# A change to a kernel

A Trainium2 kernel in raw Bass. Each change is traced through the code before it is run; then its result is given, and at the end why.

## The inputs

From the reference program:

~~~python
kernel_name = 'mk_hybrid_d1_jaxref_r8_6e7c26'
~~~

The reference program's inputs, by name, type and shape:

~~~text
L0_attn_a_x: float32 [32, 256, 128]
L0_attn_a_Wq: float32 [128, 128]
L0_attn_a_bq: float32 [128]
L0_attn_a_Wk: float32 [128, 128]
L0_attn_a_bk: float32 [128]
L0_attn_a_Wv: float32 [128, 128]
L0_attn_a_bv: float32 [128]
L0_attn_a_Wo: float32 [128, 128]
L0_attn_a_bo: float32 [128]
L0_attn_b_w_q: float32 [128, 128]
L0_attn_b_s_q: float32 []
L0_attn_b_b_q: float32 [128]
L0_attn_b_w_k: float32 [128, 128]
L0_attn_b_s_k: float32 []
L0_attn_b_b_k: float32 [128]
L0_attn_b_w_v: float32 [128, 128]
L0_attn_b_s_v: float32 []
L0_attn_b_b_v: float32 [128]
L0_attn_b_w_o: float32 [128, 128]
L0_attn_b_s_o: float32 []
L0_attn_b_b_o: float32 [128]
L0_ffn_W: float32 [128, 128]
L0_ffn_b: float32 [128]
L0_ffn_lora_down: float32 [4, 100]
L0_ffn_lora_up: float32 [50, 4]
L0_ffn_down_aux: float32 [100, 128]
L0_ffn_up_aux: float32 [128, 50]
~~~

## The kernel

This version passes the check below. Parts that the changes do not touch are left out, as marked.

~~~python
import concourse.bass as bass
from concourse import mybir
from contextlib import ExitStack
TURNS, HALF = 64, 32
T, C, H, D = 256, 128, 16, 8
TT = T // 128
TERMS = [(0, 0), (0, 1), (0, 2), (1, 0), (1, 1), (2, 0)]
TERM_RUNS = [(0, 3), (1, 2), (2, 1)]
KMAX = 72
# ... lines 10 to 18 stand in the diff
    def __init__(self, c, i=None):
        self.c, self.i = c, i
    def has(self, off):
        return 0 <= self.c + off < TURNS
    def second(self, off):
        return self.c + off >= HALF
    def ring(self, off, size):
        return (self.c + off) % size
    def lin(self, per, off, extra=0):
        base = per * (self.c + off) + extra
        return base if self.i is None else self.i * (UNROLL * per) + base
def reach(eng, sem, n, per, off, extra=0):
    if per * (n.c + off) + extra > 0:
        eng.wait_ge(sem, n.lin(per, off, extra))
def reach_all(eng, n, *targets):
    values = [(sem, n.lin(per, off, extra)) for sem, per, off, extra in targets if per * (n.c + off) + extra > 0]
    if n.i is not None:
        values = [(sem, eng.to_reg(value)) for sem, value in values]
    for sem, value in values:
        eng.wait_ge(sem, value)
def steps(eng, body):
    for first, count, looped in SEGMENTS:
        if looped:
            with eng.Fori(0, count // UNROLL) as i:
# ... lines 43 to 47 left out
PACKS = {
    "pack_first": [("ident", 128, 128), ("wqT0", 128, 128), ("wkT0", 128, 128), ("cols0", 128, 3), ("cols1", 128, 3),
                   ("lo_downT", 100, 4), ("aux_down", 100, 128), ("lo_upT", 4, 50), ("aux_upT", 50, 128),
                   ("wfT", 128, 128)],
    "pack_second": [("cos_t", 128, 512), ("sin_t", 128, 512), ("wqT1", 128, 128), ("wkT1", 128, 128)]
                   + [(f"{w}{a}{r}", 128, 128) for a in range(2)
                      for w, r in (("wvT", ""), ("woT", ""), ("woP", 0), ("woP", 1))],
    "pack_rows": [("bo0", 128, 128), ("bo1", 128, 128), ("bf", 128, 128), ("scal", 128, 4)],
}
def build(nc, io, out):
    F32, BF16 = mybir.dt.float32, mybir.dt.bfloat16
    ALU, ACT, AX = mybir.AluOpType, mybir.ActivationFunctionType, mybir.AxisListType.X
    ctx = ExitStack()
    with ctx:
        def sb(name, shape, dt=F32):
            return ctx.enter_context(nc.sbuf_tensor(name, shape, dt))
        def sem(name):
            return ctx.enter_context(nc.semaphore(name))
        mid = nc.dram_tensor("mid", [HALF, T, C], F32, kind="Internal").ap()
        parts_dram = nc.dram_tensor("parts_dram", [2, 3, 2, 128, T], BF16, kind="Internal").ap()
        rsum_dram = nc.dram_tensor("rsum_dram", [128, 32], F32, kind="Internal").ap()
        packed = {}
        for name, fields in PACKS.items():
            tile = sb(name, [128, sum(width for _, _, width in fields)])
            at = 0
            for field, rows, width in fields:
                packed[field] = tile[0:rows, at:at + width]
                at += width
            packed[name] = tile[:, :]
        ident, wfT = packed["ident"], packed["wfT"]
        cos_t, sin_t = (packed[f].rearrange("p (w t) -> p w t", w=2) for f in ("cos_t", "sin_t"))
        wqT, wkT, wvT, woT, cols, bo_rows = ([packed[f"{f}{a}"] for a in range(2)]
                                             for f in ("wqT", "wkT", "wvT", "woT", "cols", "bo"))
        woP = [[packed[f"woP{a}{r}"] for r in range(2)] for a in range(2)]
        bf_rows, scal = packed["bf"], packed["scal"]
        lo_downT, aux_down, lo_upT, aux_upT = (packed[f] for f in ("lo_downT", "aux_down", "lo_upT", "aux_upT"))
        bv_rep = sb("bv_rep", [128, 2, 128])
        lo1 = sb("lo1", [4, 128])
        lo2 = sb("lo2", [50, 128])
        half_neg = sb("half_neg", [128, TT])
        xa = sb("xa", [128, 2, 2, TT, C])
        xr = sb("xr", [128, 2, 2, TT, C])
        x2 = sb("x2", [128, 2, 2, TT, C])
        xn = sb("xn", [128, TT, C])
        xnT = sb("xnT", [128, 4, T])
# ... lines 93 to 99 stand in the diff
        ks = sb("ks", [KALL + 22, 4, H, T], BF16)
        mx = sb("mx", [128, 2, TT, H])
        mrow = sb("mrow", [H, 2, 2, T], BF16)
        vpad = sb("vpad", [128, 2, TT, 2, 8, 32])
        pt = sb("pt", [128, 4, 4, TT, T])
        o_sb = sb("o_sb", [128, 2, 2, T])
        rs = sb("rs", [128, 32])
        rinv = sb("rinv", [128, 32])
        rb = sb("rb", [128, 2, T])
        ctxn = sb("ctxn", [128, 2, T])
        xb = sb("xb", [128, TT, C])
        x1 = sb("x1", [128, TT, C])
        x1b = sb("x1b", [128, TT, C])
        x1n = sb("x1n", [128, TT, C])
        x1nT = sb("x1nT", [128, T])
        st1 = sb("st1", [128, TT, 6])
        mv1 = sb("mv1", [128, TT, 2])
        ve1 = sb("ve1", [128, TT])
        rstd1 = sb("rstd1", [128, TT])
        st2 = sb("st2", [128, TT, 6])
        mv2 = sb("mv2", [128, TT, 2])
        ve2 = sb("ve2", [128, TT])
        rstd2 = sb("rstd2", [128, TT])
# ... lines 123 to 130 stand in the diff
        xr_in = sem("xr_in")
        x2_out = sem("x2_out")
        parts_out = sem("parts_out")
        stacks_in = sem("stacks_in")
        mrows_in = sem("mrows_in")
        rsum_in = sem("rsum_in")
        rinv_out = sem("rinv_out")
        rb_in = sem("rb_in")
        aggr1, aggr2 = sem("aggr1"), sem("aggr2")
        stats1, ve1_ok, rstd1_ok, xn_ok = sem("stats1"), sem("ve1_ok"), sem("rstd1_ok"), sem("xn_ok")
        xnT_ps, xnT_ok = sem("xnT_ps"), sem("xnT_ok")
        qk_ps, qk_ok, rope_a, rope_ok = sem("qk_ps"), sem("qk_ok"), sem("rope_a"), sem("rope_ok")
        part1_ok, part2_ok, rest_ok, parts_ok = sem("part1_ok"), sem("part2_ok"), sem("rest_ok"), sem("parts_ok")
        v_ps, v_ok = sem("v_ps"), sem("v_ok")
        mx_ps = sem("mx_ps")
        mx_ok = sem("mx_ok")
        mrow_ps, mrow1_ok, mrow2_ok = sem("mrow_ps"), sem("mrow1_ok"), sem("mrow2_ok")
        st_ps = sem("st_ps")
        exp_ok = sem("exp_ok")
        pv_ps = sem("pv_ps")
        o_ok, rinv_ok, norm_ok = sem("o_ok"), sem("rinv_ok"), sem("norm_ok")
        y_ps, xb_ok, x1_ok, x1b_ok = sem("y_ps"), sem("xb_ok"), sem("x1_ok"), sem("x1b_ok")
# ... lines 153 to 158 stand in the diff
        def pair_of(tensor, n, off):
            view = tensor.rearrange("(g two) (i p) c -> p g two i c", two=2, p=128)
            base = (n.c + off) // 2 % (HALF // 2)
            if n.i is None:
                return view[:, base]
            return view[:, bass.ds(n.i * (UNROLL // 2) + base, 1)].rearrange("p g two i c -> p (g two) i c")
        @block.sync
        def _(sp):
            sp.dma_start(xa[:, 0], pair_of(io["x"], Step(FIRST), -FIRST)).then_inc(xa_in, 16)
            sp.dma_start(packed["pack_first"], io["pack_first"]).then_inc(consts_in, 16)
            sp.dma_start(packed["pack_rows"], io["pack_rows"].partition_broadcast(128)).then_inc(consts_in, 16)
            rows = KALL - 48
            for stack, value in ((qs, 0), (ks, 1)):
                sp.dma_start(stack[48:KALL], io["fill"][value].partition_broadcast(rows)
                             .unsqueeze(1).broadcast_to((rows, 4, H * T))).then_inc(fill_in, 16)
            sp.dma_start(packed["pack_second"], io["pack_second"]).then_inc(consts_in, 16)
            def load_x(n, off, to, done):
                sp.dma_start(to[:, (n.c + off) // 2 % 2], pair_of(mid if n.second(off) else io["x"], n, off)
# ... lines 177 to 195 stand in the diff
                if load_xa:
                    waits += [(xa_in, 8, 5, 0), (xn_ok, 1, 3, 0)]
                    if n.second(5):
                        waits += [(x2_out, 8, 7 - HALF, 0)]
                if load_xr:
                    waits += [(xr_in, 8, -1, 0), (xb_ok, 1, -3, 0)]
                reach_all(sp, n, *waits)
                if n.has(1):
                    for i in range(2):
                        sp.dma_start(qs[KMAX + i:KMAX + i + 1, n.ring(1, 4)], mrow[:, n.ring(1, 2), i]
                                     ).then_inc(mrows_in, 16)
                if load_xa:
                    load_x(n, 5, xa, xa_in)
                if load_xr:
                    load_x(n, -1, xr, xr_in)
                waits = []
# ... lines 212 to 226 stand in the diff
                    reach_all(sp, n, (rinv_out, 16, 0, 0), (norm_ok, 1, -1, 0))
                    back = rsum_dram.rearrange("(i j c) n -> i j (c n)", i=2, j=4)
# ... lines 229 to 238 stand in the diff
        def _(pool):
            fixed = [(half_neg[:, :], -0.5), (vpad[:, :, :, :, :, :], 0.0)]
            fixed += [(vpad[:, ring, s, i, :, 16 + i:32:2], 1.0)
                      for i in range(2) for ring in range(2) for s in range(TT)]
            assert len(fixed) == N_FIXED
            for done, (place, value) in enumerate(fixed):
                nc.gpsimd.memset(place, value).then_inc(setup_pool, 1)
# ... lines 246 to 251 stand in the diff
                    nc.gpsimd.tensor_tensor(ctxn[:, :, :], o_sb[:, n.ring(-2, 2)], rb[:, :, :], ALU.mult
                                            ).then_inc(norm_ok, 1)
                    if n.c % 2 == 0:
                        reach(pool, xr_in, n, 8, 0)
                    reach(pool, x1_ok, n, 1, -2)
# ... lines 257 to 291 stand in the diff
            act.wait_ge(consts_in, N_CONST)
# ... lines 293 to 372 stand in the diff
                    last = nc.vector.bn_stats(stat[:, i, :], x[:, i, :])
                last.then_inc(done, 1)
            def variance(stat, mv, ve, n, off, stats_sem, aggr_sem, ve_sem):
                for i in range(TT):
                    last = nc.vector.bn_aggr(mv[:, i, :], stat[:, i, :])
# ... lines 378 to 467 stand in the diff
            pe.wait_ge(setup_pool, N_FIXED)
            def key_major_scores(n, h):
                if h == 0:
                    reach(pe, mrows_in, n, 32, 1)
                reach(pe, exp_ok, n, 16, 0, ST_BEFORE[h] + 1)
                r = n.ring(0, 4)
                for s in range(TT):
                    last = mm(ps_st[:, ST_BANK[h], s], ks[0:KALL, r, h, s * 128:s * 128 + 128],
                              qs[0:KALL, r, h, :], start=True, stop=True)
                last.then_inc(st_ps, 1)
            def token_major_scores(n, h):
                if h == 0:
                    reach(pe, stacks_in, n, 96, 3)
                r = n.ring(2, 4)
                reach(pe, mx_ok, n, 16, 2, h - 1)
                for i in range(TT):
                    last = mm(ps_mx[:, h % 2, i], qs[0:KMAX, r, h, i * 128:i * 128 + 128],
                              ks[0:KMAX, r, h, :], start=True, stop=True)
                last.then_inc(mx_ps, 1)
            def times_v(n, off, u, s):
                i, r = u % 2, u // 2
                if s == 0:
                    reach(pe, exp_ok, n, 16, off, 4 * u + 4)
                    if u == 0:
                        reach(pe, v_ok, n, 1, off + 1)
                        reach(pe, o_ok, n, 1, off)
                for j in range(4):
                    last = mm(ps_pv[32 * j:32 * j + 32, r], vpad[:, n.ring(off, 2), s, i, r * 4 + j, :],
# ... lines 496 to 568 stand in the diff
                        times_v(n, 0, (k - 2) // 2, k % 2)
                    if k < 2 and n.has(-1):
                        times_v(n, -1, 3, k)
            steps(pe, step)
def kernel(**inputs):
    import numpy as np
    import concourse.bacc as bacc
    from concourse.bass_utils import run_bass_kernel_spmd
    g = {k: np.asarray(v) for k, v in inputs.items()}
    a, b, f = "L0_attn_a_", "L0_attn_b_", "L0_ffn_"
    names = [(a + "Wq", a + "Wk", a + "Wv", a + "Wo", a + "bq", a + "bk", a + "bv", a + "bo"),
             (b + "w_q", b + "w_k", b + "w_v", b + "w_o", b + "b_q", b + "b_k", b + "b_v", b + "b_o")]
    qk_order = np.array([8 * h + d for d in range(8) for h in range(16)])
    head = lambda i, r, j: 4 * (2 * r + i) + j
# ... lines 583 to 585 left out
    cos_t = np.repeat(np.cos(angle), 16, axis=0)
    sin_t = np.repeat(np.sin(angle), 16, axis=0)
    cos_t = np.concatenate([cos_t, cos_t]).astype(np.float32)
    sin_t = np.concatenate([-sin_t, sin_t]).astype(np.float32)
    fields = {
        "ident": np.eye(128, dtype=np.float32),
        "cos_t": np.concatenate([cos_t, cos_t], axis=1), "sin_t": np.concatenate([sin_t, sin_t], axis=1),
        "wfT": g[f + "W"].T, "lo_downT": g[f + "lora_down"].T, "aux_down": g[f + "down_aux"],
        "lo_upT": g[f + "lora_up"].T, "aux_upT": g[f + "up_aux"].T, "bf": g[f + "b"],
        "scal": np.stack([g[b + "s_q"], g[b + "s_k"], g[b + "s_v"], g[b + "s_o"]]).reshape(4),
    }
    for n, (wq, wk, wv, wo, bq, bk, bv, bo) in enumerate(names):
        fields[f"wqT{n}"] = g[wq][qk_order].T
        fields[f"wkT{n}"] = g[wk][qk_order].T
        fields[f"wvT{n}"] = g[wv][v_order].T
        fields[f"woT{n}"] = g[wo].T
        fields[f"cols{n}"] = np.stack([g[bq][qk_order], g[bk][qk_order], g[bv]], axis=1)
        fields[f"bo{n}"] = g[bo]
        for r in range(2):
            padded = np.zeros((128, 128), np.float32)
            for i in range(2):
                for j in range(4):
                    padded[32 * j + i:32 * j + 16:2] = g[wo].T[8 * head(i, r, j):8 * head(i, r, j) + 8]
            fields[f"woP{n}{r}"] = padded
    arrays = {"x": g[a + "x"],
              "fill": np.stack([np.zeros(H * T), np.ones(H * T)]).astype(mybir.dt.np(mybir.dt.bfloat16))}
    for name, pack in PACKS.items():
        if name == "pack_rows":
            arrays[name] = np.concatenate([fields[field] for field, _, _ in pack])
            continue
        tile = np.zeros((128, sum(width for _, _, width in pack)), np.float32)
        at = 0
        for field, rows, width in pack:
            tile[0:rows, at:at + width] = fields[field]
            at += width
# ... lines 621 to 629 left out
~~~

## The check

Each version is built for the chip and then run in the instruction-level simulator with its race detector on. The run must end, and the outputs must be finite and agree with the reference within bounds. A version can fail by a data race, a semaphore race, a deadlock, NaN or inf, wrong values, a read of memory that it has not written, or a refusal by the build. The simulator fills memory that was never written with NaN and refuses most reads of bytes that still belong to an earlier tile. The race detector takes semaphore waits and drains, with what follows from them, as order. Queue order serves between TensorE's matmuls and transposes, except in the row-tile case below; on another engine it does not order a compute instruction's write after an earlier compute instruction's read, whatever the distance. It also counts as data races, when nothing orders them, two engines on one PSUM bank and 32-partition quadrant, reads included; two matmuls from different row tiles of one tiling mode into one bank and quadrant; and two Pool instructions in which different Q7 cores both read or both write the same 16 partitions, the cores being counted from each operand's start partition. A wait on an engine's compute instruction covers its earlier compute instructions. Most reads of SBUF or PSUM bytes last written under another tensor's name are refused, padding included.

## Change 1, to the kernel above

~~~diff
--- before.py
+++ after.py
@@ -10,9 +10,10 @@
 KALL = 74
 SLOTS = H // 2
 LN_EPS = 1e-5
-FIRST, LAST = -5, TURNS + 2
+FIRST, LAST = -5, TURNS + 3
 UNROLL = 4
-SEGMENTS = [(FIRST, 12, False), (7, 20, True), (27, 8, False), (35, 24, True), (59, 8, False)]
+SEGMENTS = [(FIRST, 12, False), (7, 20, True), (27, 12, False), (39, 20, True), (59, 9, False)]
+assert SEGMENTS[-1][0] + SEGMENTS[-1][1] - 1 == LAST
 ST_BANK = [0, 1, 2] * 5 + [1]
 ST_BEFORE = [max(j for j in range(-H, h) if ST_BANK[j % H] == ST_BANK[h]) for h in range(H)]
 class Step:
@@ -93,7 +94,7 @@
         qk_raw = sb("qk_raw", [128, 2, T])
         qk_swap = sb("qk_swap", [128, 2, T])
         qk_cos = sb("qk_cos", [128, 2, T])
-        qk = sb("qk", [128, 2, T])
+        qk = sb("qk", [128, 2, 2, T])
         rest = sb("rest", [128, 2, T])
         part = sb("part", [128, 3, 2, T], BF16)
         qs = sb("qs", [KALL + 22, 4, H, T], BF16)
@@ -123,8 +124,7 @@
         ps_st = ctx.enter_context(nc.psum_tensor("ps_st", [128, 3, TT, T], F32))
         ps_mx = ctx.enter_context(nc.psum_tensor("ps_mx", [128, 2, TT, T], F32))
         ps_pv = ctx.enter_context(nc.psum_tensor("ps_pv", [128, 2, T], F32))
-        ps_a = ctx.enter_context(nc.psum_tensor("ps_a", [128, 512], F32))
-        ps_b = ctx.enter_context(nc.psum_tensor("ps_b", [128, 512], F32))
+        ps_small = ctx.enter_context(nc.psum_tensor("ps_small", [128, 2, 512], F32))
         consts_in, fill_in = sem("consts_in"), sem("fill_in")
         setup_pe, setup_dve, setup_pool = sem("setup_pe"), sem("setup_dve"), sem("setup_pool")
         xa_in = sem("xa_in")
@@ -153,6 +153,17 @@
         stats2, ve2_ok, rstd2_ok, x1n_ok = sem("stats2"), sem("ve2_ok"), sem("rstd2_ok"), sem("x1n_ok")
         x1nT_ps, x1nT_ok = sem("x1nT_ps"), sem("x1nT_ok")
         z_ps, x2_ok = sem("z_ps"), sem("x2_ok")
+        SMALL = {"xnT": (4, xnT_ok), "mrow": (1, mrow2_ok), "qk": (4, qk_ok), "x1nT": (-3, x1nT_ok),
+                 "y": (-2, x1_ok), "v": (1, v_ok), "z": (-3, x2_ok)}
+        ORDER = list(SMALL)
+        def small(n, name, later=0):
+            return ps_small[:, (n.c - later + ORDER.index(name)) % 2]
+        def small_bank_free(eng, n, name):
+            for at in range(ORDER.index(name) - 2, -3 * len(ORDER), -2):
+                off, reader = SMALL[ORDER[at % len(ORDER)]]
+                off += at // len(ORDER)
+                if n.has(off):
+                    return reach(eng, reader, n, 1, off + 1)
         block = ctx.enter_context(nc.Block())
         N_CONST = 16 * len(PACKS)
         N_FIXED = 10
@@ -177,19 +188,7 @@
                              ).then_inc(done, 16)
             def step(n):
                 load_xa, load_xr = n.c % 2 and n.has(5) and n.c > FIRST, n.c % 2 and n.has(-1)
-                store = n.c % 2 == 0 and n.has(-3)
-                if n.has(3):
-                    reach_all(sp, n,
-                              (stacks_in, 96, 3, 0),
-                              (parts_out, 16, 4, 0),
-                              (st_ps, 16, 0, 0))
-                    src = parts_dram[n.ring(3, 2)].rearrange("s w (d h) t -> s w d (h t)", d=D)
-                    row = 0
-                    for a, many in TERM_RUNS:
-                        q_src = src[a:a + 1, 0].broadcast_to((many, D, H * T))
-                        sp.dma_start(qs[row:row + many * D, n.ring(3, 4)], q_src).then_inc(stacks_in, 16)
-                        sp.dma_start(ks[row:row + many * D, n.ring(3, 4)], src[0:many, 1]).then_inc(stacks_in, 16)
-                        row += many * D
+                store = n.c % 2 and n.has(-4)
                 waits = []
                 if n.has(1):
                     waits += [(mrows_in, 32, 1, 0), (mrow1_ok, 1, 2, 0), (mrow2_ok, 1, 2, 0)]
@@ -212,15 +211,29 @@
                 if n.has(-1):
                     waits += [(rsum_in, 32, -1, 0), (o_ok, 1, 0, 0), (rinv_ok, 1, -1, 0)]
                 if store:
-                    waits += [(x2_out, 8, -4, 0), (x2_ok, 1, -2, 0)]
+                    waits += [(x2_out, 8, -5, 0), (x2_ok, 1, -3, 0)]
                 reach_all(sp, n, *waits)
                 if n.has(-1):
                     for i in range(2):
                         sp.dma_start(rs[64 * i:64 * i + 64, :], o_sb[16 + i:128:32, n.ring(-1, 2)]
                                      ).then_inc(rsum_in, 16)
                 if store:
-                    sp.dma_start(pair_of(out if n.second(-3) else mid, n, -4), x2[:, (n.c - 4) // 2 % 2]
+                    sp.dma_start(pair_of(out if n.second(-4) else mid, n, -5), x2[:, (n.c - 5) // 2 % 2]
                                  ).then_inc(x2_out, 16)
+                if n.has(3):
+                    reach_all(sp, n, (parts_ok, 1, 4, 0), (stacks_in, 96, 3, 0))
+                    sp.dma_start(parts_dram[n.ring(3, 2)].rearrange("s w p t -> p (s w) t"),
+                                 part[:, :, :, :].rearrange("p s w t -> p (s w) t")).then_inc(parts_out, 16)
+                    reach_all(sp, n,
+                              (parts_out, 16, 4, 0),
+                              (st_ps, 16, 0, 0))
+                    src = parts_dram[n.ring(3, 2)].rearrange("s w (d h) t -> s w d (h t)", d=D)
+                    row = 0
+                    for a, many in TERM_RUNS:
+                        q_src = src[a:a + 1, 0].broadcast_to((many, D, H * T))
+                        sp.dma_start(qs[row:row + many * D, n.ring(3, 4)], q_src).then_inc(stacks_in, 16)
+                        sp.dma_start(ks[row:row + many * D, n.ring(3, 4)], src[0:many, 1]).then_inc(stacks_in, 16)
+                        row += many * D
                 if n.has(-1):
                     reach_all(sp, n, (rinv_ok, 1, 0, 0), (rb_in, 32, -1, 0))
                     sp.dma_start(rsum_dram, rinv[:, :]).then_inc(rinv_out, 16)
@@ -229,10 +242,6 @@
                     for i in range(2):
                         sp.dma_start(rb[i:128:2], back[i].unsqueeze(1).broadcast_to((4, 16, 512))
                                      ).then_inc(rb_in, 16)
-                if n.has(4):
-                    reach_all(sp, n, (parts_ok, 1, 5, 0), (stacks_in, 96, 3, 0))
-                    sp.dma_start(parts_dram[n.ring(4, 2)].rearrange("s w p t -> p (s w) t"),
-                                 part[:, :, :, :].rearrange("p s w t -> p (s w) t")).then_inc(parts_out, 16)
             steps(sp, step)
             sp.wait_ge(x2_out, 8 * TURNS)
         @block.gpsimd
@@ -246,6 +255,16 @@
                 pool.wait_ge(setup_pool, done + 1)
             pool.wait_ge(setup_dve, 5)
             def step(n):
+                if n.has(-3):
+                    reach(pool, ve2_ok, n, 1, -2)
+                    nc.gpsimd.tensor_tensor(rstd2[:, :], ve2[:, :], half_neg[:, :], ALU.pow).then_inc(rstd2_ok, 1)
+                if n.has(3):
+                    now = qk[:, n.ring(3, 2)]
+                    reach(pool, part1_ok, n, 1, 4)
+                    nc.gpsimd.tensor_tensor(part[:, 1], now, part[:, 0], ALU.subtract)
+                    nc.gpsimd.tensor_tensor(rest[:, :, :], now, part[:, 0], ALU.subtract).then_inc(rest_ok, 1)
+                    reach(pool, rest_ok, n, 1, 4)
+                    nc.gpsimd.tensor_tensor(part[:, 2], rest[:, :, :], part[:, 1], ALU.subtract).then_inc(parts_ok, 1)
                 if n.has(-2):
                     reach(pool, rb_in, n, 32, -1)
                     reach(pool, y_ps, n, 1, -2)
@@ -257,35 +276,21 @@
                     bias = bo_rows[int(n.second(-2))].unsqueeze(1).broadcast_to((128, TT, C))
                     nc.gpsimd.tensor_tensor(xb[:, :, :], xr[:, (n.c - 2) // 2 % 2, n.c % 2], bias, ALU.add
                                             ).then_inc(xb_ok, 1)
-                rope = n.has(4) and not n.second(4)
-                if rope:
-                    reach(pool, qk_ok, n, 1, 5)
-                    nc.gpsimd.tensor_tensor(qk_cos[:, :, :], qk_raw[:, :, :], cos_t, ALU.mult)
-                    nc.gpsimd.tensor_tensor(qk_swap[:, :, :], qk_swap[:, :, :], sin_t, ALU.mult
-                                            ).then_inc(rope_a, 1)
-                if n.has(-2):
-                    reach(pool, ve2_ok, n, 1, -1)
-                    nc.gpsimd.tensor_tensor(rstd2[:, :], ve2[:, :], half_neg[:, :], ALU.pow).then_inc(rstd2_ok, 1)
-                if rope:
-                    reach(pool, rope_a, n, 1, 5)
-                    reach(pool, parts_ok, n, 1, 4)
-                    nc.gpsimd.tensor_tensor(qk[:, :, :], qk_cos[:, :, :], qk_swap[:, :, :], ALU.add
-                                            ).then_inc(rope_ok, 1)
-                if n.has(-2):
-                    reach(pool, x1_ok, n, 1, -1)
-                    reach(pool, x2_ok, n, 1, -2)
+                if n.has(-3):
+                    reach(pool, x2_ok, n, 1, -3)
                     nc.gpsimd.tensor_tensor(x1b[:, :, :], x1[:, :, :],
                                             bf_rows.unsqueeze(1).broadcast_to((128, TT, C)), ALU.add
                                             ).then_inc(x1b_ok, 1)
                 if n.has(5):
                     reach(pool, ve1_ok, n, 1, 6)
                     nc.gpsimd.tensor_tensor(rstd1[:, :], ve1[:, :], half_neg[:, :], ALU.pow).then_inc(rstd1_ok, 1)
-                if n.has(4):
-                    reach(pool, part1_ok, n, 1, 5)
-                    nc.gpsimd.tensor_tensor(part[:, 1], qk[:, :, :], part[:, 0], ALU.subtract)
-                    nc.gpsimd.tensor_tensor(rest[:, :, :], qk[:, :, :], part[:, 0], ALU.subtract).then_inc(rest_ok, 1)
-                    reach(pool, rest_ok, n, 1, 5)
-                    nc.gpsimd.tensor_tensor(part[:, 2], rest[:, :, :], part[:, 1], ALU.subtract).then_inc(parts_ok, 1)
+                if n.has(4) and not n.second(4):
+                    reach(pool, qk_ok, n, 1, 5)
+                    nc.gpsimd.tensor_tensor(qk_cos[:, :, :], qk_raw[:, :, :], cos_t, ALU.mult)
+                    nc.gpsimd.tensor_tensor(qk_swap[:, :, :], qk_swap[:, :, :], sin_t, ALU.mult).then_inc(rope_a, 1)
+                    reach(pool, rope_a, n, 1, 5)
+                    nc.gpsimd.tensor_tensor(qk[:, n.ring(4, 2)], qk_cos[:, :, :], qk_swap[:, :, :], ALU.add
+                                            ).then_inc(rope_ok, 1)
             steps(pool, step)
         @block.scalar
         def _(act):
@@ -293,80 +298,79 @@
             act.wait_ge(setup_pool, N_FIXED)
             act.wait_ge(setup_dve, 5)
             def qk_out(n, w, half):
-                src = ps_b[:, w * T:(w + 1) * T]
+                src = small(n, "qk")[:, w * T:(w + 1) * T]
                 if n.second(4):
-                    return nc.scalar.activation(qk[:, w], src, ACT.Identity, scale=scal[:, w:w + 1],
+                    return nc.scalar.activation(qk[:, n.ring(4, 2), w], src, ACT.Identity, scale=scal[:, w:w + 1],
                                                 bias=cols[1][:, w:w + 1])
                 if half == 0:
                     return nc.scalar.activation(qk_raw[:, w], src, ACT.Identity, bias=cols[0][:, w:w + 1])
                 to, of = (slice(0, 64), slice(64, 128)) if half == 1 else (slice(64, 128), slice(0, 64))
                 return nc.scalar.activation(qk_swap[to, w], src[of], ACT.Identity, bias=cols[0][of, w:w + 1])
             def step(n):
-                for k in range(SLOTS):
-                    for h in (2 * k, 2 * k + 1):
-                        if n.has(0):
-                            u = h // 4
-                            act.wait_ge(st_ps, n.lin(16, 0, h + 1))
-                            if h % 4 == 0:
-                                reach(act, pv_ps, n, 4, -1, u + 1)
-                            nc.scalar.activation(pt[:, u, h % 4], ps_st[:, ST_BANK[h]], ACT.Exp,
-                                                 scale=float(D) ** -0.5).then_inc(exp_ok, 1)
-                        if h % 2 == 0 and k in (4, 5) and n.has(4) and not n.second(4):
-                            qk_out(n, k - 4, 1)
-                    if k == 1 and n.has(4):
+                for h in range(H):
+                    if n.has(0):
+                        u = h // 4
+                        act.wait_ge(st_ps, n.lin(16, 0, h + 1))
+                        if h % 4 == 0:
+                            reach(act, pv_ps, n, 4, -1, u + 1)
+                        nc.scalar.activation(pt[:, u, h % 4], ps_st[:, ST_BANK[h]], ACT.Exp,
+                                             scale=float(D) ** -0.5).then_inc(exp_ok, 1)
+                    if h == 1 and n.has(4):
                         reach(act, xnT_ps, n, 1, 5)
                         reach(act, v_ps, n, 1, 1)
-                        nc.scalar.activation(xnT[:, n.ring(4, 4)], ps_b[:, 0:T], ACT.Copy).then_inc(xnT_ok, 1)
-                    if k == 2 and n.has(1):
+                        nc.scalar.activation(xnT[:, n.ring(4, 4)], small(n, "xnT")[:, 0:T], ACT.Copy
+                                             ).then_inc(xnT_ok, 1)
+                    if h == 3 and n.has(1):
                         reach(act, mrow_ps, n, 1, 2)
                         reach(act, mrows_in, n, 32, 0)
-                        nc.scalar.activation(mrow[:, n.ring(1, 2), 0], ps_a[0:H, 0:T], ACT.Copy).then_inc(mrow1_ok, 1)
-                    if k == 2 and n.has(-1):
+                        nc.scalar.activation(mrow[:, n.ring(1, 2), 0], small(n, "mrow")[0:H, 0:T], ACT.Copy
+                                             ).then_inc(mrow1_ok, 1)
+                    if h == 4 and n.has(-1):
                         reach(act, pv_ps, n, 4, 0)
                         reach(act, norm_ok, n, 1, -2)
                         nc.scalar.activation(o_sb[:, n.ring(-1, 2)], ps_pv[:, :, :], ACT.Copy).then_inc(o_ok, 1)
-                    if k == 3 and n.has(4):
+                    if n.has(4) and n.second(4) and h == 5:
                         reach(act, qk_ps, n, 1, 5)
-                        if n.second(4):
-                            reach(act, parts_ok, n, 1, 4)
-                        else:
+                        reach(act, parts_ok, n, 1, 3)
+                        qk_out(n, 0, 0)
+                        qk_out(n, 1, 0).then_inc(qk_ok, 1)
+                    if n.has(4) and not n.second(4) and h in (5, 6, 8):
+                        if h == 5:
+                            reach(act, qk_ps, n, 1, 5)
                             reach(act, rope_ok, n, 1, 4)
-                        qk_out(n, 0, 0)
-                        last = qk_out(n, 1, 0)
-                        if n.second(4):
+                        lot = (5, 6, 8).index(h)
+                        qk_out(n, 0, lot)
+                        last = qk_out(n, 1, lot)
+                        if lot == 2:
                             last.then_inc(qk_ok, 1)
-                    if k in (4, 5) and n.has(4) and not n.second(4):
-                        last = qk_out(n, k - 4, 2)
-                        if k == 5:
-                            last.then_inc(qk_ok, 1)
-                    if k == 6 and n.has(1):
+                    if h == 7 and n.has(-3):
+                        reach(act, x1nT_ps, n, 1, -2)
+                        reach(act, z_ps, n, 1, -3)
+                        nc.scalar.activation(x1nT[:, :], small(n, "x1nT")[:, 0:T], ACT.Copy).then_inc(x1nT_ok, 1)
+                    if h == 13 and n.has(1):
                         reach(act, v_ps, n, 1, 2)
                         reach(act, pv_ps, n, 4, 0)
                         scale = scal[:, 2:3] if n.second(1) else 1.0
-                        src = ps_b[:, 0:TT * C].rearrange("p (s i h d) -> p s i h d", s=TT, i=2, h=8)
+                        src = small(n, "v")[:, 0:TT * C].rearrange("p (s i h d) -> p s i h d", s=TT, i=2, h=8)
                         for i in range(2):
                             last = nc.scalar.activation(vpad[:, n.ring(1, 2), :, i, :, i:16:2], src[:, :, i],
                                                         ACT.Identity, scale=scale)
                         last.then_inc(v_ok, 1)
-                    if k == 7 and n.has(-2):
-                        reach(act, x1nT_ps, n, 1, -1)
-                        reach(act, z_ps, n, 1, -2)
-                        nc.scalar.activation(x1nT[:, :], ps_a[:, 0:T], ACT.Copy).then_inc(x1nT_ok, 1)
             steps(act, step)
         @block.vector
         def _(dve):
             dve.wait_ge(consts_in, N_CONST)
             dve.wait_ge(setup_pe, 1)
-            nc.vector.tensor_copy(lo1[:, :], ps_a[0:4, 0:128]).then_inc(setup_dve, 1)
+            nc.vector.tensor_copy(lo1[:, :], ps_small[0:4, 0, 0:128]).then_inc(setup_dve, 1)
             for a in range(2):
                 nc.vector.tensor_copy(bv_rep[:, a], cols[a][:, 2:3].broadcast_to((128, 128)))
             dve.wait_ge(setup_pe, 2)
-            nc.vector.tensor_copy(lo2[:, :], ps_a[0:50, 0:128]).then_inc(setup_dve, 1)
+            nc.vector.tensor_copy(lo2[:, :], ps_small[0:50, 0, 0:128]).then_inc(setup_dve, 1)
             dve.wait_ge(setup_pe, 3)
-            nc.vector.tensor_tensor(wfT, ps_a[:, 0:128], wfT, ALU.add).then_inc(setup_dve, 1)
+            nc.vector.tensor_tensor(wfT, ps_small[:, 0, 0:128], wfT, ALU.add).then_inc(setup_dve, 1)
             dve.wait_ge(setup_pe, 4)
-            nc.vector.tensor_tensor(bo_rows[0], ps_a[:, 0:128], bo_rows[0], ALU.add).then_inc(setup_dve, 1)
-            nc.vector.scalar_tensor_tensor(bo_rows[1], ps_a[:, 128:256], scal[:, 3:4], bo_rows[1],
+            nc.vector.tensor_tensor(bo_rows[0], ps_small[:, 0, 0:128], bo_rows[0], ALU.add).then_inc(setup_dve, 1)
+            nc.vector.scalar_tensor_tensor(bo_rows[1], ps_small[:, 0, 128:256], scal[:, 3:4], bo_rows[1],
                                            ALU.mult, ALU.add).then_inc(setup_dve, 1)
             def statistics(x, stat, done):
                 for i in range(TT):
@@ -378,90 +382,90 @@
                 last.then_inc(aggr_sem, 1)
                 reach(dve, aggr_sem, n, 1, off, 1)
                 nc.vector.tensor_scalar(ve[:, :], mv[:, :, 1], LN_EPS, None, ALU.add).then_inc(ve_sem, 1)
+            def tiles(bank):
+                return bank[:, 0:TT * C].rearrange("p (i c) -> p i c", i=TT)
             def step(n):
                 xa_now = xa[:, (n.c + 5) // 2 % 2, (n.c + 5) % 2]
-                for k in range(SLOTS):
-                    if k == 0 and n.has(2):
-                        reach(dve, mrow_ps, n, 1, 1)
-                    for b in range(2):
-                        if b == 1 and k == 5 and n.has(-2):
-                            reach(dve, stats2, n, 1, -1)
-                        if b == 1 and k == 6 and n.has(5):
-                            reach(dve, stats1, n, 1, 6)
-                        if n.has(2):
-                            dve.wait_ge(mx_ps, n.lin(16, 2, 2 * k + b + 1))
-                            nc.vector.tensor_reduce(mx[:, n.ring(2, 2), :, 2 * k + b], ps_mx[:, b], AX, ALU.max,
-                                                    negate=True).then_inc(mx_ok, 1)
-                    if k == 0 and n.has(-3):
-                        reach(dve, z_ps, n, 1, -2)
-                        reach(dve, x1b_ok, n, 1, -2)
+                for h in range(H):
+                    if h == 9 and n.has(5):
+                        reach(dve, stats1, n, 1, 6)
+                    if h == 15 and n.has(-2):
+                        reach(dve, stats2, n, 1, -1)
+                    if n.has(2):
+                        if h == 0:
+                            reach(dve, mrow_ps, n, 1, 1)
+                        dve.wait_ge(mx_ps, n.lin(16, 2, h + 1))
+                        nc.vector.tensor_reduce(mx[:, n.ring(2, 2), :, h], ps_mx[:, h % 2], AX, ALU.max,
+                                                negate=True).then_inc(mx_ok, 1)
+                    if h == 0 and n.has(-4):
+                        reach(dve, z_ps, n, 1, -3)
+                        if n.c % 2 == 0:
+                            reach(dve, x2_out, n, 8, -6)
+                        nc.vector.tensor_tensor(x2[:, (n.c - 4) // 2 % 2, n.c % 2], tiles(small(n, "z", 1)),
+                                                x1b[:, :, :], ALU.add).then_inc(x2_ok, 1)
+                    if h == 0 and n.has(3):
+                        if n.second(3):
+                            reach(dve, qk_ok, n, 1, 4)
+                        else:
+                            reach(dve, rope_ok, n, 1, 4)
+                        reach(dve, parts_out, n, 16, 3)
+                        nc.vector.tensor_copy(part[:, 0], qk[:, n.ring(3, 2)]).then_inc(part1_ok, 1)
+                    if h == 2 and n.has(-3):
+                        reach(dve, rstd2_ok, n, 1, -2)
+                        reach(dve, x1nT_ps, n, 1, -3)
+                        for i in range(TT):
+                            last = nc.vector.tensor_scalar(x1n[:, i], x1[:, i], mv2[:, i, 0:1], rstd2[:, i:i + 1],
+                                                           ALU.subtract, ALU.mult)
+                        last.then_inc(x1n_ok, 1)
+                    if h == 4 and n.has(1):
+                        reach(dve, mrow1_ok, n, 1, 2)
+                        nc.vector.tensor_tensor(mrow[:, n.ring(1, 2), 1], small(n, "mrow")[0:H, 0:T],
+                                                mrow[:, n.ring(1, 2), 0], ALU.subtract).then_inc(mrow2_ok, 1)
+                    if h == 7 and n.has(5):
                         if n.c % 2:
-                            reach(dve, x2_out, n, 8, -7)
-                        nc.vector.tensor_tensor(x2[:, (n.c - 3) // 2 % 2, (n.c - 3) % 2],
-                                                ps_a[:, 0:TT * C].rearrange("p (i c) -> p i c", i=TT), x1b[:, :, :],
-                                                ALU.add).then_inc(x2_ok, 1)
-                    if k == 2 and n.has(1):
-                        reach(dve, mrow1_ok, n, 1, 2)
-                        nc.vector.tensor_tensor(mrow[:, n.ring(1, 2), 1], ps_a[0:H, 0:T], mrow[:, n.ring(1, 2), 0],
-                                                ALU.subtract).then_inc(mrow2_ok, 1)
-                    if k == 4 and n.has(-2):
+                            reach(dve, xa_in, n, 8, 7)
+                        statistics(xa_now, st1, stats1)
+                    if h == 9 and n.has(5):
+                        variance(st1, mv1, ve1, n, 5, stats1, aggr1, ve1_ok)
+                    if h == 10 and n.has(-1):
+                        reach(dve, rsum_in, n, 32, 0)
+                        reach(dve, rinv_out, n, 16, -1)
+                        nc.vector.reciprocal(rinv[:, :], rs[:, :]).then_inc(rinv_ok, 1)
+                    if h == 12 and n.has(-2):
                         reach(dve, y_ps, n, 1, -1)
                         reach(dve, xb_ok, n, 1, -1)
                         reach(dve, x1b_ok, n, 1, -2)
-                        y = ps_a[:, 0:TT * C].rearrange("p (i c) -> p i c", i=TT)
+                        y = tiles(small(n, "y"))
                         if n.second(-2):
                             nc.vector.scalar_tensor_tensor(x1[:, :, :], y, scal[:, 3:4], xb[:, :, :],
                                                            ALU.mult, ALU.add).then_inc(x1_ok, 1)
                         else:
                             nc.vector.tensor_tensor(x1[:, :, :], y, xb[:, :, :], ALU.add).then_inc(x1_ok, 1)
+                    if h == 13 and n.has(-2):
                         reach(dve, x1_ok, n, 1, -1)
                         statistics(x1, st2, stats2)
-                    if k == 5 and n.has(-2):
+                    if h == 14 and n.has(5):
+                        reach(dve, rstd1_ok, n, 1, 6)
+                        reach(dve, xnT_ps, n, 1, 5)
+                        for i in range(TT):
+                            last = nc.vector.tensor_scalar(xn[:, i], xa_now[:, i], mv1[:, i, 0:1], rstd1[:, i:i + 1],
+                                                           ALU.subtract, ALU.mult)
+                        last.then_inc(xn_ok, 1)
+                    if h == 15 and n.has(-2):
                         variance(st2, mv2, ve2, n, -2, stats2, aggr2, ve2_ok)
-                    if k == 5 and n.has(-1):
-                        reach(dve, rsum_in, n, 32, 0)
-                        reach(dve, rinv_out, n, 16, -1)
-                        nc.vector.reciprocal(rinv[:, :], rs[:, :]).then_inc(rinv_ok, 1)
-                    if k == 5 and n.has(5):
-                        if n.c % 2:
-                            reach(dve, xa_in, n, 8, 7)
-                        statistics(xa_now, st1, stats1)
-                    if k == 6 and n.has(5):
-                        variance(st1, mv1, ve1, n, 5, stats1, aggr1, ve1_ok)
-                    if k == 6 and n.has(-2):
-                        reach(dve, rstd2_ok, n, 1, -1)
-                        reach(dve, x1nT_ps, n, 1, -2)
-                        for i in range(TT):
-                            last = nc.vector.tensor_scalar(x1n[:, i], x1[:, i], mv2[:, i, 0:1], rstd2[:, i:i + 1],
-                                                           ALU.subtract, ALU.mult)
-                        last.then_inc(x1n_ok, 1)
-                if n.has(5):
-                    reach(dve, rstd1_ok, n, 1, 6)
-                    reach(dve, xnT_ps, n, 1, 5)
-                    for i in range(TT):
-                        last = nc.vector.tensor_scalar(xn[:, i], xa_now[:, i], mv1[:, i, 0:1], rstd1[:, i:i + 1],
-                                                       ALU.subtract, ALU.mult)
-                    last.then_inc(xn_ok, 1)
-                if n.has(4):
-                    if n.second(4):
-                        reach(dve, qk_ok, n, 1, 5)
-                    else:
-                        reach(dve, rope_ok, n, 1, 5)
-                    reach(dve, parts_out, n, 16, 4)
-                    nc.vector.tensor_copy(part[:, 0], qk[:, :, :]).then_inc(part1_ok, 1)
             steps(dve, step)
         @block.tensor
         def _(pe):
             mm = nc.tensor.matmul
             pe.wait_ge(consts_in, N_CONST)
-            mm(ps_a[0:4, 0:128], lo_downT, aux_down, start=True, stop=True).then_inc(setup_pe, 1)
+            mm(ps_small[0:4, 0, 0:128], lo_downT, aux_down, start=True, stop=True).then_inc(setup_pe, 1)
             pe.wait_ge(setup_dve, 1)
-            mm(ps_a[0:50, 0:128], lo_upT, lo1[:, :], start=True, stop=True).then_inc(setup_pe, 1)
+            mm(ps_small[0:50, 0, 0:128], lo_upT, lo1[:, :], start=True, stop=True).then_inc(setup_pe, 1)
             pe.wait_ge(setup_dve, 2)
-            mm(ps_a[:, 0:128], lo2[:, :], aux_upT, start=True, stop=True).then_inc(setup_pe, 1)
+            mm(ps_small[:, 0, 0:128], lo2[:, :], aux_upT, start=True, stop=True).then_inc(setup_pe, 1)
             pe.wait_ge(setup_dve, 3)
             for a in range(2):
-                last = mm(ps_a[:, a * 128:a * 128 + 128], bv_rep[:, a], woT[a], start=True, stop=True)
+                last = mm(ps_small[:, 0, a * 128:a * 128 + 128], bv_rep[:, a], woT[a], start=True, stop=True)
             last.then_inc(setup_pe, 1)
             pe.wait_ge(setup_dve, 5)
             pe.wait_ge(fill_in, 32)
@@ -496,73 +500,58 @@
                               pt[:, u, j, s], start=(i == 0 and s == 0), stop=(i == 1 and s == 1))
                 if s == 1:
                     last.then_inc(pv_ps, 1)
-            def small_product(n, k):
-                if k == 0 and n.has(-3):
+            def small_product(n, name):
+                off, _ = SMALL[name]
+                if not n.has(off):
+                    return
+                bank, a = small(n, name), int(n.second(off))
+                small_bank_free(pe, n, name)
+                if name == "xnT":
+                    reach(pe, xn_ok, n, 1, 5)
+                    for i in range(TT):
+                        last = nc.tensor.transpose(bank[:, i * 128:i * 128 + 128], xn[:, i], ident)
+                    last.then_inc(xnT_ps, 1)
+                if name == "mrow":
+                    reach(pe, mx_ok, n, 16, 2)
+                    for i in range(TT):
+                        last = nc.tensor.transpose(bank[0:H, i * 128:i * 128 + 128], mx[:, n.ring(1, 2), i, :], ident)
+                    last.then_inc(mrow_ps, 1)
+                if name == "qk":
+                    reach(pe, xnT_ok, n, 1, 5)
+                    for w, weight in enumerate((wqT, wkT)):
+                        last = mm(bank[:, w * T:(w + 1) * T], weight[a], xnT[:, n.ring(4, 4)], start=True, stop=True)
+                    last.then_inc(qk_ps, 1)
+                if name == "x1nT":
+                    reach(pe, x1n_ok, n, 1, -2)
+                    for i in range(TT):
+                        last = nc.tensor.transpose(bank[:, i * 128:i * 128 + 128], x1n[:, i], ident)
+                    last.then_inc(x1nT_ps, 1)
+                if name == "y":
+                    reach(pe, norm_ok, n, 1, -1)
+                    for i in range(TT):
+                        for r in range(2):
+                            last = mm(bank[:, i * C:i * C + C], ctxn[:, r, i * 128:i * 128 + 128], woP[a][r],
+                                      start=(r == 0), stop=(r == 1))
+                    last.then_inc(y_ps, 1)
+                if name == "v":
+                    for i in range(TT):
+                        last = mm(bank[:, i * C:i * C + C], xnT[:, n.ring(1, 4), i * 128:i * 128 + 128], wvT[a],
+                                  start=True, stop=True)
+                    last.then_inc(v_ps, 1)
+                if name == "z":
                     reach(pe, x1nT_ok, n, 1, -2)
                     for i in range(TT):
-                        last = mm(ps_a[:, i * C:i * C + C], x1nT[:, i * 128:i * 128 + 128], wfT,
+                        last = mm(bank[:, i * C:i * C + C], x1nT[:, i * 128:i * 128 + 128], wfT,
                                   start=True, stop=True)
                     last.then_inc(z_ps, 1)
-                if k == 1 and n.has(4):
-                    reach(pe, xn_ok, n, 1, 5)
-                    if n.has(0):
-                        reach(pe, v_ok, n, 1, 1)
-                    else:
-                        reach(pe, qk_ok, n, 1, 4)
-                    for i in range(TT):
-                        last = nc.tensor.transpose(ps_b[:, i * 128:i * 128 + 128], xn[:, i], ident)
-                    last.then_inc(xnT_ps, 1)
-                if k == 2 and n.has(1):
-                    reach(pe, mx_ok, n, 16, 2)
-                    if n.has(-3):
-                        reach(pe, x2_ok, n, 1, -2)
-                    else:
-                        reach(pe, mrow2_ok, n, 1, 1)
-                    for i in range(TT):
-                        last = mm(ps_a[0:H, i * 128:i * 128 + 128], mx[:, n.ring(1, 2), i, :], ident,
-                                  start=True, stop=True)
-                    last.then_inc(mrow_ps, 1)
-                if k == 3 and n.has(4):
-                    a = int(n.second(4))
-                    reach(pe, xnT_ok, n, 1, 5)
-                    for w, weight in enumerate((wqT, wkT)):
-                        last = mm(ps_b[:, w * T:(w + 1) * T], weight[a], xnT[:, n.ring(4, 4)],
-                                  start=True, stop=True)
-                    last.then_inc(qk_ps, 1)
-                if k == 4 and n.has(-2):
-                    a = int(n.second(-2))
-                    reach(pe, norm_ok, n, 1, -1)
-                    if n.has(1):
-                        reach(pe, mrow2_ok, n, 1, 2)
-                    else:
-                        reach(pe, x2_ok, n, 1, -2)
-                    for i in range(TT):
-                        for r in range(2):
-                            last = mm(ps_a[:, i * C:i * C + C], ctxn[:, r, i * 128:i * 128 + 128], woP[a][r],
-                                      start=(r == 0), stop=(r == 1))
-                    last.then_inc(y_ps, 1)
-                if k == 6 and n.has(1):
-                    a = int(n.second(1))
-                    if n.has(4):
-                        reach(pe, qk_ok, n, 1, 5)
-                    else:
-                        reach(pe, v_ok, n, 1, 1)
-                    for i in range(TT):
-                        last = mm(ps_b[:, i * C:i * C + C], xnT[:, n.ring(1, 4), i * 128:i * 128 + 128], wvT[a],
-                                  start=True, stop=True)
-                    last.then_inc(v_ps, 1)
-                if k == 7 and n.has(-2):
-                    reach(pe, x1n_ok, n, 1, -1)
-                    for i in range(TT):
-                        last = nc.tensor.transpose(ps_a[:, i * 128:i * 128 + 128], x1n[:, i], ident)
-                    last.then_inc(x1nT_ps, 1)
+            AT_SLOT = {0: "xnT", 1: "mrow", 2: "qk", 3: "x1nT", 5: "y", 6: "v", 7: "z"}
             def step(n):
                 for k in range(SLOTS):
                     for h in (2 * k, 2 * k + 1):
                         if n.has(0):
                             key_major_scores(n, h)
-                        if h % 2 == 0:
-                            small_product(n, k)
+                        if h % 2 == 0 and k in AT_SLOT:
+                            small_product(n, AT_SLOT[k])
                         if n.has(2):
                             token_major_scores(n, h)
                     if k >= 2 and n.has(0):
~~~

### Trace

1. The hunks, in order.
   - Constants: `LAST` becomes 67 and `SEGMENTS` changes.
   - `qk` becomes a ring of two.
   - `ps_a`/`ps_b` become `ps_small` [128,2,512]. `SMALL`, `small` and `small_bank_free` are added.
   - SP: the store moves to turns c-5 and c-4. The part DMA and the stack loads come together for turn c+3.
   - Pool: reordered. `rstd2` and `x1b` now serve turn c-3, and the part work serves c+3.
   - ACT: loops over h, with new positions.
   - DVE: `x2` serves turn c-4, `x1n` c-3 and `part[:,0]` c+3. `x2` loses its `x1b_ok` wait.
   - PE: small products follow `AT_SLOT`. `mrow` becomes a transpose.

2. Segments: -5+12=7, 7+20=27, 27+12=39, 39+20=59, and 59+9-1=67. The assert holds. In the first loop c+5 reaches 31 at most, so `second` stays false. In the second loop c-5 is at least 34 and c+5 at most 63. Both counts divide by 4, and every ring has length 2 or 4. The control is uniform.

3. PSUM space: `ps_st` takes 3 banks, `ps_mx` 2, `ps_pv` 1 and `ps_small` 2, which makes 8. `qk` grows by 2 KiB per partition, a small growth.

4. Do the small banks alternate safely? The bank is (c + index) % 2, and seven names per step make the parity of 7c+index agree with it. `AT_SLOT` issues the products in ORDER. At middle step 20:
   - `xnT` waits `v_ok` ≥ 21.
   - `mrow` waits `x2_ok` ≥ 17 (z of step 19, turn 16).
   - `x1nT` waits `mrow2_ok` ≥ 22.
   - `y` waits `qk_ok` ≥ 25, `v` waits `x1nT_ok` ≥ 18, and `z` waits `x1_ok` ≥ 19.

   `mrow2_ok` follows `mrow1_ok`, so it covers both readers of that bank. At step 66, `x1nT` finds z of step 65 (`x2_ok` ≥ 63) and `z` finds `x1nT` of step 65. Setup use of bank 0 ends before `setup_dve` 5. Every bank reuse is closed.

5. `mrow` as a transpose: in [128,16], identity 128x128, out [16,128] in fp32. `stop/start` are absent, but nothing accumulates in that bank across products. The Trainium skill's note on flag clearing harms only an open group, and `y` issues its r=0/r=1 pairs back to back.

6. The `qk` ring: Pool writes turn c+4 over turn c+2. Pool's own reads of c+2 lie behind `rest_ok` ≥ c+3 in the previous step. The DVE copy of c+2 lies behind `part1_ok` ≥ c+4 of this step. ACT in the second half waits `parts_ok` ≥ c+3, which covers turn c+2. `qk_cos` reuse follows `qk_ok`, for which ACT had waited `rope_ok` ≥ c+4. `rest` reuse follows `part1_ok`, then `parts_out`, then the older `parts_ok`. All closed.

7. SP: at step 20 the part DMA waits `parts_ok` 24 and `stacks_in` 96*23, so the `parts_dram` slot of turn 21 has been read. Stacks of turn 23 go into slot 3, last used by turn 19, behind `st_ps` 320. The store at c=5 takes turns 0,1 after `x2_ok` ≥ 2. At c=35 it takes 30,31 to `mid`, and at c=67 it takes 62,63. The first `mid` load at c=27 waits `x2_out` 16, long posted. `x2` slot reuse at even c waits 8*(c-6), and those turns were stored at step c-3.

8. Deadlock on the new order? In step 20:
   - DVE h=0 feeds Pool's part work.
   - SP's parts DMA follows `o_ok` (ACT h=4) and `mrow2_ok` (DVE h=4).
   - PE `x1nT` at slot 3 needs DVE h=2.
   - PE `y` needs `norm_ok` 19, whose input `rb` SP sent in step 19.
   - DVE h=12 needs `y_ps` from slot 5 and `x1b_ok` 18, which needs only DVE h=0.
   - `z` at slot 7 needs `x1_ok` from DVE h=12.

   No cycle appears in the printed lines.

9. `x1` reuse: DVE writes turn c-2 at h=12, after its own `x1n` read of c-3 at h=2. Queue order does not serve here. The `y_ps` ≥ c-1 wait does, since PE issued `y` after waiting `x1n_ok` ≥ c-2 for `x1nT`. The same chain protects `mv2`. Pool's `x1b` read of `x1` needs turn c-3 written: the `ve2_ok` ≥ c-2 wait at the top of the Pool step covers it.

10. Removed wait: `x2` formerly had `reach(dve, x1b_ok, n, 1, -2)`. It now has `reach(dve, z_ps, n, 1, -3)` and, at even c, an `x2_out` wait. Who orders the read of `x1b` for turn c-4? In a middle step, c=20, turn 16: Pool writes it in step 19. DVE in step 19 at h=12 waited `reach(dve, x1b_ok, n, 1, -2)` = 17, which covers turn 16. Closed there, but that wait sits under `n.has(-2)`.

11. The last trips. Turn 62 is read at c=66. Step 65 has `has(-2)` (turn 63), so DVE waited `x1b_ok` 63 and turn 62 is covered. Turn 63 is read at c=67. Pool writes it in step 66 under `has(-3)`. In step 66 `has(-2)` asks for turn 64, which is false, so DVE makes no `x1b_ok` wait. At c=67, odd, only `z_ps` ≥ 64 is waited.

12. Does `z_ps` 64 imply `x1b_ok` 64? PE's `z` at step 66 waits `x1nT_ok` 64. ACT's copy waits `x1nT_ps` 64 and `z_ps` 63. PE's transpose waits `x1n_ok` 64 and `x2_ok` 63. DVE's `x1n` waits `rstd2_ok` 64 and `x1nT_ps` 63. That `rstd2` is the first Pool instruction of step 66, and `x1b` is issued after it. A wait on a compute instruction covers its engine's earlier compute instructions, not later ones. No other DVE wait runs in step 66 or 67: `has(-1)`, `has(1)`, `has(2)`, `has(3)` and `has(5)` are all false. Pool's `x1b` write of turn 63 and DVE's read of it are therefore unordered.

13. In time the Pool add would probably finish before PE, ACT and PE again reach `z`, so values may well come out right. The detector goes by semaphore order, and the missing edge exists on every schedule. No earlier fault appeared in banks, rings or space. The forecast is a data race on `x1b` between Pool in step 66 and the `x2` addition in step 67.

Verdict before the run: it fails with a data race (chance of passing: 6 in 100).

### Result

The version failed with a data race.

~~~text
RaceCondition: Single-core race (core 0)
READ(x1b) without proper synchronization with prior op WRITE(x1b) which is Pool instruction #623, but this READ is only synchronized with Pool instructions through #622.
Prior Instruction I-2060 :  PL TensorTensor wait:S[x2_ok]>=63 out=[dt.float32@x1b_set:[[256, 128], [1, 256]]] in=[dt.float32@x1_set:[[256, 128], [1, 256]], dt.float32@pack_rows_set+256:[[388, 128], [0, 2], [1, 128]]] op=AluOpType.add  update:S[x1b_ok]++1
Current Instruction I-6982 : DVE TensorTensor wait:S[z_ps]>=64 out=[dt.float32@x2_set+768:[[1024, 128], [1, 256]]] in=[dt.float32@ps_small_set:[[1024, 128], [1, 256]], dt.float32@x1b_set:[[256, 128], [1, 256]]] op=AluOpType.add  update:S[x2_ok]++1
~~~

## Trying a fix

Steps 10 to 12 found this fault. Pool instruction #623 is the `x1b` write for turn 63 in step 66, the one waiting `x2_ok` 63. The DVE addition in step 67 waits only `z_ps` 64, so it is ordered through #622; it needs `x1b_ok` 64.

~~~diff
--- before.py
+++ after.py
@@ -400,4 +400,5 @@
                     if h == 0 and n.has(-4):
                         reach(dve, z_ps, n, 1, -3)
+                        reach(dve, x1b_ok, n, 1, -3)
                         if n.c % 2 == 0:
                             reach(dve, x2_out, n, 8, -6)
~~~

At c=67 the new wait asks for `x1b_ok` 64, exactly Pool's write of turn 63 and the final count. At c=20 it asks for 17, already awaited in step 19. No cycle arises: Pool's last addition needs `x2_ok` 63 from DVE in step 66. The next `x1b_ok` increment follows this addition through `x2_ok`, so no semaphore race is added. A second fault hidden behind the first is the remaining risk. Chance of passing: 88 in 100.

The patched version passed the check.

The run confirms the missing edge and shows no second fault in the simulator; the patched version was not run on a chip. The patch cures the fault. In earlier steps the added wait asks for a count that DVE has already awaited in the step before, so only step 67 gains new order. Nothing of the change is given up.

## Why change 1 failed

By the check's rule, a wait on an engine's compute instruction covers its earlier compute instructions, not later ones. Before the change the `x2` addition had its own `x1b_ok` wait under `n.has(-3)`, the guard of the addition itself, so it held in the last step too. The Trainium skill's architecture page calls engines independent and unsynchronised access to one memory a real hazard. A wrong value there would need Pool's add to lag the whole PE and ACT chain.

The trace in hindsight. The forecast before the run of change 1 was right. Steps 10 to 12 decided it.

Step 12 is false in "No other DVE wait runs in step 66 or 67": at h=0 of step 66 DVE also waits `z_ps` 63 and `x2_out` 8*60=480. Neither covers the `x1b` write of turn 63.

Step 8 is false in "which needs only DVE h=0": at step 20 the `x1b` add also queues behind Pool's `rb_in` 608, `y_ps` 18 and other waits.

The failing run settles the missing order. The passing run of the patched version, which differs by one added wait, settles in the simulator the doubts of steps 4 to 9 on banks, rings and deadlock.

To carry over. When a consumer moves to a later step and loses its own wait, check the drain steps: a neighbour's wait that covers it may stand under a turn guard that turns false one step earlier. Where a chain of waits must cover it instead, find the exact instruction on the producer's queue where the chain ends.
